# A change to a kernel

A Trainium2 kernel in raw Bass. Each change is traced through the code before it is run; then its result is given, and at the end why.

## The inputs

The reference program's inputs, by name, type and shape:

~~~text
x: float32 [3125, 256]
src: int32 [53125]
dst: int32 [53125]
edge_attr_4: float32 [53125, 4]
edge_attr_8: float32 [53125, 8]
node_vec1: float32 [3125, 1]
L0_gnn_W_sc0: float32 [64, 64]
L0_gnn_W_sc1: float32 [64, 64]
L0_gnn_W_lin1_0: float32 [64, 64]
L0_gnn_W_lin1_1: float32 [64, 64]
L0_gnn_fc_w0: float32 [8, 64]
L0_gnn_fc_w1: float32 [64, 256]
L0_gnn_W_lin2_0: float32 [128, 64]
L0_gnn_W_lin2_1: float32 [128, 64]
L0_ffn_gamma: float32 [256]
L0_ffn_beta: float32 [256]
L0_ffn_Wr: float32 [256, 8]
L0_ffn_br: float32 [8]
L0_ffn_W1: float32 [8, 256, 512]
L0_ffn_b1: float32 [8, 512]
L0_ffn_W2: float32 [8, 512, 256]
L0_ffn_b2: float32 [8, 256]
L1_gnn_W1: float32 [256, 256]
L1_gnn_a_src1: float32 [4, 64]
L1_gnn_a_dst1: float32 [4, 64]
L1_gnn_b1: float32 [256]
L1_gnn_W2: float32 [256, 256]
L1_gnn_a_src2: float32 [4, 64]
L1_gnn_a_dst2: float32 [4, 64]
L1_gnn_b2: float32 [256]
L1_gnn_W3: float32 [256, 256]
L1_gnn_a_src3: float32 [4, 64]
L1_gnn_a_dst3: float32 [4, 64]
L1_gnn_b3: float32 [256]
L1_ffn_W_gat: float32 [256, 16]
L1_ffn_att_src: float32 [4, 4]
L1_ffn_att_dst: float32 [4, 4]
L1_ffn_b_gat: float32 [16]
L1_ffn_ln_gamma: float32 [16]
L1_ffn_ln_beta: float32 [16]
L1_ffn_W1: float32 [4, 256, 512]
L1_ffn_b1: float32 [4, 512]
L1_ffn_W2: float32 [4, 512, 256]
L1_ffn_b2: float32 [4, 256]
L1_ffn_edge_index: int32 [2, 32768]
~~~

## The kernel

This version passes the check below. Parts that the changes do not touch are left out, as marked.

~~~python
import numpy as np
from contextlib import ExitStack
from collections import namedtuple
import concourse.bass as bass
from concourse import mybir
F32 = mybir.dt.float32
BF16 = mybir.dt.bfloat16
I32 = mybir.dt.int32
ALU = mybir.AluOpType
ACT = mybir.ActivationFunctionType
AX = mybir.AxisListType
ds = bass.ds
P = 128
N = 3125
D = 256
# ... lines 16 to 18 left out
G = 4
LAG = 2
# ... lines 21 to 24 left out
Constants = namedtuple("Constants", "ident ident_b ramp ramp_b part before upper ones")
# ... lines 26 to 32 left out
def serial(eng, sem, base=0):
    n = [0]
    def step(ins):
        ins.then_inc(sem, 1)
        n[0] += 1
        eng.wait_ge(sem, base + n[0])
# ... lines 39 to 41 left out
def after(eng, sem, count):
    if not isinstance(count, int) or count > 0:
        eng.wait_ge(sem, count)
# ... lines 45 to 65 left out
class Scope:
# ... lines 67 to 76 left out
    def sb(self, name, shape, dt=F32):
        return self.ctx.enter_context(self.nc.sbuf_tensor(f"{self.name}_{name}", shape, dt))
    def ps(self, name, shape, dt=F32):
        return self.ctx.enter_context(self.nc.psum_tensor(f"{self.name}_{name}", shape, dt))
    def sem(self, name):
        self.used.append(self.nc.alloc_semaphore(f"{self.name}_{name}"))
        return self.used[-1]
    def sems(self, name, n):
        return [self.sem(f"{name}{i}") for i in range(n)]
def make_constants(nc, S):
    c = Constants(
        ident=S.sb("ident", [P, P]), ident_b=S.sb("ident_b", [P, P], BF16),
        ramp=S.sb("ramp", [P, P]), ramp_b=S.sb("ramp_b", [P, P], BF16),
        part=S.sb("part", [P, 1]), before=S.sb("before", [P, P]), upper=S.sb("upper", [P, P]),
        ones=S.sb("ones", [P, 1]))
    with Scope(nc, "const") as L:
        ramp_i = L.sb("ramp_i", [P, P], I32)
        part_i = L.sb("part_i", [P, 1], I32)
        made = L.sem("made")
        chain = L.sem("chain")
        with nc.Block() as block:
# ... lines 98 to 102 left out
            def _(dve):
# ... lines 104 to 108 left out
                link(nc.vector.tensor_copy(c.part[:, :], part_i[:, :]))
                link(nc.vector.tensor_scalar(c.ident[:, :], c.ramp[:, :], c.part[:, :], None, ALU.is_equal))
                link(nc.vector.tensor_scalar(c.before[:, :], c.ramp[:, :], c.part[:, :], None, ALU.is_lt))
                link(nc.vector.tensor_scalar(c.upper[:, :], c.ramp[:, :], c.part[:, :], None, ALU.is_gt))
                link(nc.vector.tensor_copy(c.ident_b[:, :], c.ident[:, :]))
    return c
def sort_edges(nc, C, plan, tag, src, dst, attr, sorted_dram, block_of):
    T, KT, W, g = plan.tiles, plan.out, plan.width, SORT_G
    H = NB + 1
    with Scope(nc, f"sort{tag}") as L:
# ... lines 119 to 134 left out
        loaded, chain, blank, chain2 = L.sem("loaded"), L.sem("chain"), L.sem("blank"), L.sem("chain2")
        oh_made, hist_done = L.sem("oh_made"), L.sem("hist_done")
        def one_hots(s, t):
            nc.vector.tensor_tensor(
                oh_low[s][:, :].rearrange("p (t d) -> p t d", t=g),
                C.ramp_b[:, :].unsqueeze(1).to_broadcast([P, g, P]),
                low[:, ds(t, g)].unsqueeze(2).to_broadcast([P, g, P]), ALU.is_equal)
            return nc.vector.tensor_tensor(
                oh_blk[s][:, :].rearrange("p (t d) -> p t d", t=g),
                C.ramp_b[:, 0:H].unsqueeze(1).to_broadcast([P, g, H]),
                blk[:, ds(t, g)].unsqueeze(2).to_broadcast([P, g, H]), ALU.is_equal)
# ... lines 146 to 200 left out
        with Scope(nc, f"base{tag}") as B:
# ... lines 202 to 212 left out
            bchain, tiles_made, roomy, excl, cmp, summed = (
                B.sem(n) for n in ("chain", "tiles_made", "roomy", "excl", "cmp", "summed"))
            with nc.Block() as block:
# ... lines 216 to 219 left out
                def _(dve):
# ... lines 221 to 237 left out
                    dve.wait_ge(summed, 1)
                    link(nc.vector.tensor_scalar(block_of[0:1, 0:KT], ps2[0:1, 0:KT], -1.0, None, ALU.add))
                @block.tensor
                def _(pe):
# ... lines 242 to 245 left out
                    nc.tensor.matmul(ps2[0:1, 0:KT], C.ones[0:NB, 0:1], begun[0:NB, :],
                                     start=True, stop=True).then_inc(summed, 1)
# ... lines 248 to 256 left out
        oh2, blkT_made, blkT_copied, rows_made, compared, snapped, counted, looked, added, placed, rec_ready, gate = (
            L.sem(n) for n in ("oh2", "blkT_made", "blkT_copied", "rows_made", "compared", "snapped", "counted",
                               "looked", "added", "placed", "rec_ready", "gate"))
        sent = L.sems("sent", RING)
        V = T // g
        with nc.Block() as block:
            @block.vector
            def _(dve):
                def step(u, s, i):
                    if there(u + 1, V):
                        dve.wait_ge(rows_made, u + 2)
                        after(dve, placed, u)
                        for q in range(g):
                            last = nc.vector.scalar_tensor_tensor(
# ... lines 271 to 273 left out
                        last.then_inc(compared, 1)
                    if there(u + 2, V):
                        one_hots((s + 2) % RING, (u + 2) * g).then_inc(oh2, 1)
                    if there(u, V):
                        dve.wait_ge(looked, u * g + 3 * g)
                        for q in range(g):
                            last = nc.vector.scalar_tensor_tensor(
# ... lines 281 to 283 left out
                        last.then_inc(added, 1)
                        dve.wait_ge(added, u + 3)
# ... lines 286 to 288 left out
                dve.sem_inc(added, 2)
# ... lines 290 to 315 left out
            def _(pe):
# ... lines 317 to 323 left out
                def step(u, s, i):
                    s1 = (s + 1) % RING
                    if there(u, V):
                        pe.wait_ge(blkT_copied, u + 1)
                        pe.wait_ge(added, u + 1)
# ... lines 329 to 337 left out
                    if there(u + 1, V):
                        pe.wait_ge(compared, u + 2)
                        for q in range(g):
                            out = row_ps[s1 % 2][:, q * P:(q + 1) * P]
                            nc.tensor.matmul(out, blk128[:, ds((u + 1) * g + q, 1)].to_broadcast([P, P]),
                                             C.ident_b[:, :], start=True, stop=False)
                            mm = nc.tensor.matmul(out, low[:, ds((u + 1) * g + q, 1)].to_broadcast([P, P]),
# ... lines 345 to 355 left out
            def _(pool):
                with pool.Fori(0, V // RING) as i:
                    for s in range(RING):
                        u = i * RING + s
                        pool.wait_ge(placed, u + 1)
                        nc.gpsimd.sem_inc(gate, 1)
                        pool.wait_ge(rec_ready, u + 1)
                        nc.gpsimd.sem_inc(gate, 1)
# ... lines 364 to 369 left out
def loads(eng, sem, pairs):
    for dst, src in pairs:
        eng.dma_start(dst, src).then_inc(sem, 16)
    return 16 * len(pairs)
class Edges:
    def __init__(self, S, tag, plan):
        KT, R = plan.out, plan.rows
# ... lines 377 to 390 left out
def prepare_edges(nc, C, E, tag, rec_dram, rec):
    KT, W, R = E.plan.out, E.plan.width, E.plan.rows
    E.rec3 = rec[:, :].rearrange("p (k w) -> p k w", w=W)
    with Scope(nc, f"prep{tag}") as L:
# ... lines 395 to 402 left out
        got, chain, turned, copied, ended = (L.sem(n) for n in ("got", "chain", "turned", "copied", "ended"))
        with nc.Block() as block:
# ... lines 405 to 411 left out
            def _(pe):
# ... lines 413 to 417 left out
                nc.tensor.transpose(ends_ps[0:4, 0:R], dst_s[0:R, 0:1].to_broadcast([R, 4]), C.ident[0:R, 0:R])
                nc.tensor.transpose(ends_ps[0:4, R:2 * R], dst_s[0:R, 511:512].to_broadcast([R, 4]),
# ... lines 420 to 461 left out
def layer_norm(nc, tag, src, dst, width=D, eps=1e-5, scale=None, shift=None):
    with Scope(nc, f"ln{tag}") as L:
        stats = L.sb("stats", [P, NB * 6])
        mean = L.sb("mean", [P, NB])
        gap = L.sb("gap", [P, NB])
        dev = L.sb("dev", [P, NB])
        counted, var_ready, root, chain, normed = (
            L.sem(n) for n in ("counted", "var_ready", "root", "chain", "normed"))
        s6 = stats[:, :].rearrange("p (b t) -> p b t", t=6)
        with nc.Block() as block:
            @block.vector
            def _(dve):
                link = serial(dve, chain)
                with dve.Fori(0, NB) as b:
                    nc.vector.bn_stats(stats[:, ds(b * 6, 6)], src[:, ds(b * width, width)]).then_inc(counted, 1)
                dve.wait_ge(counted, NB)
                nc.vector.tensor_tensor(mean[:, :], s6[:, :, 1], s6[:, :, 4], ALU.add)
                nc.vector.tensor_tensor(dev[:, :], s6[:, :, 2], s6[:, :, 5], ALU.add)
                link(nc.vector.tensor_tensor(gap[:, :], s6[:, :, 1], s6[:, :, 4], ALU.subtract))
                link(nc.vector.tensor_tensor(gap[:, :], gap[:, :], gap[:, :], ALU.mult))
                link(nc.vector.tensor_scalar(dev[:, :], dev[:, :], 1.0 / width, eps, ALU.mult, ALU.add))
                nc.vector.tensor_scalar(mean[:, :], mean[:, :], 0.5, None, ALU.mult)
                nc.vector.scalar_tensor_tensor(dev[:, :], gap[:, :], 0.25, dev[:, :], ALU.mult,
                                               ALU.add).then_inc(var_ready, 1)
                dve.wait_ge(root, 1)
                link(nc.vector.reciprocal(dev[:, :], dev[:, :]))
                with dve.Fori(0, NB) as b:
                    nc.vector.tensor_scalar(dst[:, ds(b * width, width)], src[:, ds(b * width, width)],
                                            mean[:, ds(b, 1)], dev[:, ds(b, 1)],
                                            ALU.subtract, ALU.mult).then_inc(normed, 1)
                if scale is not None:
                    dve.wait_ge(normed, NB)
                    d3 = dst[:, :].rearrange("p (b d) -> p b d", d=width)
                    link(nc.vector.tensor_tensor(d3, d3, scale.unsqueeze(1).to_broadcast([P, NB, width]), ALU.mult))
                    link(nc.vector.tensor_tensor(d3, d3, shift.unsqueeze(1).to_broadcast([P, NB, width]), ALU.add))
            @block.scalar
            def _(act):
# ... lines 499 to 505 stand in the diff
        z = L.sb("z", [P, NB])
        z8 = L.sb("z8", [P, NB])
        with Scope(nc, "eqn") as M:
            xn = M.sb("xn", [P, NB * D])
            layer_norm(nc, "eq", x, xn)
            w = M.sb("w", [MUL, 4 * MUL])
            xs = M.sb("xs", [P, D])
            xT = M.sb("xT", [MUL, 4 * P])
            row = [M.sb(f"row{s}", [P, D]) for s in range(2)]
            xT_ps = M.ps("xT_ps", [P, 512])
            o_ps = M.ps("o_ps", [P, 512])
            gate, ld, zed, split, turned, copied, made, owned, rowed, chain = (
                M.sem(n) for n in ("gate", "ld", "zed", "split", "turned", "copied", "made", "owned", "rowed", "chain"))
            stored = M.sems("stored", 2)
            with nc.Block() as block:
                @block.sync
                def _(sp):
                    loads(sp, ld, [(w[:, 0:64], a["L0_gnn_W_sc0"]), (w[:, 64:128], a["L0_gnn_W_lin1_0"]),
                                   (w[:, 128:192], a["L0_gnn_W_sc1"]), (w[:, 192:256], a["L0_gnn_W_lin1_1"]),
                                   (z[:, :], a["node_vec1"])])
                @block.vector
                def _(dve):
                    link = serial(dve, chain)
                    dve.wait_ge(ld, 80)
                    w3 = w[:, :].rearrange("p (g k v) -> p g k v", g=2, k=2)
                    link(nc.vector.tensor_scalar(w3[:, :, 0, :], w3[:, :, 0, :], float(np.float32(np.sin(np.pi / 8))),
                                                 None, ALU.mult))
                    nc.vector.tensor_scalar(z8[:, :], z[:, :], MUL ** -0.5, None, ALU.mult).then_inc(zed, 1)
                    dve.wait_ge(zed, 1)
                    def node(b, s, n, before):
                        dve.wait_ge(made, n + 1)
                        o3 = o_ps[:, :].rearrange("p (j k v) -> p j k v", j=4, k=2)
                        xb = x[:, ds(b * D, D)]
                        nc.vector.scalar_tensor_tensor(xb[:, 0:MUL], o3[:, 0, 0, :], z8[:, ds(b, 1)], xb[:, 0:MUL],
                                                       ALU.mult, ALU.add)
# ... lines 541 to 562 left out
                def _(pe):
                    pe.wait_ge(ld, 80)
                    pe.wait_ge(zed, 1)
                    with pe.Fori(0, NB) as b:
                        pe.wait_ge(split, b + 1)
                        pe.wait_ge(copied, b)
                        pe.sem_inc(gate, 1)
                        for j in range(4):
                            mm = nc.tensor.transpose(xT_ps[0:MUL, j * P:(j + 1) * P], xs[:, j * MUL:(j + 1) * MUL],
                                                     C.ident[:, :])
                        mm.then_inc(turned, 1)
                        pe.wait_ge(copied, b + 1)
                        pe.wait_ge(rowed, b)
                        for j in range(4):
                            k = 0 if j == 0 else 2 * MUL
                            mm = nc.tensor.matmul(o_ps[:, j * P:(j + 1) * P], xT[:, j * P:(j + 1) * P],
                                                  w[:, k:k + 2 * MUL], start=True, stop=True)
                        mm.then_inc(made, 1)
                @block.gpsimd
                def _(pool):
                    def store(b, s, n):
                        pool.wait_ge(rowed, n + 1)
                        nc.gpsimd.dma_start(table[ds(b * P, P), 0:D], row[s][:, :]).then_inc(stored[s], 16)
                    with pool.Fori(0, NB // 2) as i:
                        store(i * 2, 0, i * 2)
                        store(i * 2 + 1, 1, i * 2 + 1)
                    store(NB - 1, 0, NB - 1)
                    pool.wait_ge(stored[0], 16 * (NB // 2 + 1))
                    pool.wait_ge(stored[1], 16 * (NB // 2))
        acc = L.sb("acc", [P, NB * 512])
        with Scope(nc, "eqe") as M:
            fc0 = M.sb("fc0", [G * 8, G * MUL])
            fc1 = M.sb("fc1", [2 * MUL, 4 * MUL])
            idx = [M.sb(f"idx{s}", [P, G], I32) for s in range(RING)]
            got = [M.sb(f"got{s}", [P, G * D]) for s in range(RING)]
            attr = [M.sb(f"attr{s}", [P, G * 8]) for s in range(2)]
            attrT = M.sb("attrT", [G * 8, P])
# ... lines 600 to 605 stand in the diff
            w_ps = [M.ps(f"w_ps{s}", [P, 1024]) for s in range(2)]
            sum_ps = [M.ps(f"sum_ps{s}", [P, 512]) for s in range(2)]
# ... lines 608 to 615 stand in the diff
            AHEAD = 4
            with nc.Block() as block:
                @block.sync
                def _(sp):
                    sp.wait_ge(cleared, 2)
                    loads(sp, ld, [(fc0[8 * t:8 * t + 8, MUL * k:MUL * k + MUL], a["L0_gnn_fc_w0"])
                                   for t, k in enumerate((0, 2, 1, 3))]
                          + [(fc1[k * MUL:(k + 1) * MUL, to * MUL:(to + 1) * MUL],
                              a["L0_gnn_fc_w1"][:, w * MUL:(w + 1) * MUL])
                             for k in range(2) for to, w in enumerate((0, 2, 1, 3))])
                @block.gpsimd
                def _(pool):
# ... lines 628 to 635 stand in the diff
                            ALU.mult).then_inc(sized_pool, 1)
                    def step(u, s, i):
                        if there(u + 2, V):
                            s2 = (s + 2) % RING
                            pool.wait_ge(arrived[s2], (i + (1 + (s + 2) // RING)) * (16 * G))
                            after(pool, messaged, (u + 1) * G)
                            size(u + 2, s2)
                        if there(u + 4, V):
                            pool.wait_ge(idxed, u + 5)
                            nc.gpsimd.sem_inc(gate, 1)
                            for t in range(G):
                                nc.gpsimd.indirect_dma_start(
                                    got[s][:, t * D:(t + 1) * D], None, table[:, 0:D],
                                    bass.IndirectOffsetOnAxis(ap=idx[s][:, t:t + 1], axis=0)).then_inc(arrived[s], 16)
                    run_steps(pool, step, V, AHEAD)
                @block.vector
                def _(dve):
                    blks = Blocks(dve, "eqe_blk", block_of)
                    link = serial(dve, chain)
                    nc.vector.memset(acc[:, :], 0.0).then_inc(cleared, 1)
                    dve.wait_ge(cleared, 2)
                    dve.wait_ge(ld, 16 * (G + 8))
                    link(nc.vector.tensor_scalar(fc1[:, :], fc1[:, :], MUL ** -0.5, None, ALU.mult))
# ... lines 659 to 691 stand in the diff
                                dst = acc[:, ds(blks.of[s * G + t] * 512, 512)]
                                nc.vector.tensor_tensor(dst, dst, sum_ps[t % 2][:, :], ALU.add).then_inc(added, 1)
                    dve.sem_inc(added, 2)
                    run_steps(dve, step, V, AHEAD, blks.load)
                @block.scalar
                def _(act):
                    def step(u, s, i):
                        if there(u + 4, V):
                            after(act, turned, u + 3)
                            nc.scalar.activation(attr[s % 2][:, :].rearrange("p (t f) -> p t f", t=G),
                                                 E.rec3[:, ds((u + 4) * G, G), 6:14], ACT.Copy).then_inc(attred, 1)
                            after(act, sized_pool, u + 1)
                            after(act, sized_act, u + 1)
                            nc.scalar.activation(idx[s][:, :], E.src[:, ds((u + 4) * G, G)], ACT.Copy).then_inc(idxed, 1)
                        if there(u + 2, V):
                            s2 = (s + 2) % RING
                            act.wait_ge(arrived[s2], (i + (1 + (s + 2) // RING)) * (16 * G))
                            after(act, messaged, (u + 1) * G)
                            for t in range(G):
                                row = got[s2][:, t * D:(t + 1) * D]
                                to = sized[s % 2][:, t * MSG:(t + 1) * MSG]
                                of = [E.rec3[:, ds((u + 2) * G + t, 1), 2 + c] for c in range(4)]
                                last = nc.scalar.activation(to[:, 0:D], row, ACT.Copy, scale=of[0])
                                for c in range(3):
                                    last = nc.scalar.activation(to[:, (4 + c) * MUL:(5 + c) * MUL], row[:, 0:MUL], ACT.Copy,
                                                                scale=of[1 + c])
                            last.then_inc(sized_act, 1)
                        if there(u + 3, V):
                            act.wait_ge(hidden, u + 4)
                            after(act, weighted, u + 2)
                            nc.scalar.activation(hid[(s + 1) % 2][:, :], hid_ps[:, 0:G * MUL], ACT.Silu,
                                                 scale=8 ** -0.5).then_inc(silued, 1)
                        if there(u + 4, V):
                            act.wait_ge(turned, u + 5)
                            after(act, hidden, u + 4)
                            nc.scalar.activation(attrT[:, :], small_ps[0:G * 8, 0:P], ACT.Copy).then_inc(copied, 1)
                    run_steps(act, step, V, AHEAD)
                @block.tensor
                def _(pe):
                    def ahead(u, s):
                        if there(u + 3, V):
                            pe.wait_ge(copied, u + 4)
                            after(pe, silued, u + 3)
                            for k in range(2):
                                mm = nc.tensor.matmul(hid_ps[:, k * P:(k + 1) * P], fc0[:, k * P:(k + 1) * P],
                                                      attrT[:, :], start=True, stop=True)
                            mm.then_inc(hidden, 1)
                        if there(u + 4, V):
                            pe.wait_ge(attred, u + 5)
                            after(pe, copied, u + 4)
                            nc.tensor.transpose(small_ps[0:G * 8, 0:P], attr[s % 2][:, :],
                                                C.ident[:, :]).then_inc(turned, 1)
                    def step(u, s, i):
                        for t in range(G):
                            if there(u, V):
                                pe.wait_ge(messaged, u * G + (t + 1))
                                pe.wait_ge(added, u * G + (t + 1))
# ... lines 749 to 758 stand in the diff
                                if t % 2 == 0:
                                    after(pe, messaged, u * G + (t + 2))
                                half = slice(t // 2 * MUL, (t // 2 + 1) * MUL)
                                mm = nc.tensor.matmul(w_ps[s % 2][:, t * D:(t + 1) * D],
                                                      hid[s % 2][half, t % 2 * P:(t % 2 + 1) * P], fc1[half, :],
                                                      start=True, stop=True)
                                if t == G - 1:
                                    mm.then_inc(weighted, 1)
                            if t == 1:
                                ahead(u, s)
                    pe.sem_inc(summed, G)
                    pe.wait_ge(ready, 1)
                    pe.wait_ge(ld, 16 * (G + 8))
                    run_steps(pe, step, V, AHEAD)
        with Scope(nc, "eqo") as M:
            w2 = M.sb("w2", [P, 2 * MUL])
            y = M.sb("y", [P, 512])
            yT = M.sb("yT", [P, 512])
            yT_ps = M.ps("yT_ps", [P, 512])
            o_ps = M.ps("o_ps", [P, 512])
            ld, ready, taken, turned, copied, made, mixed_s = (
                M.sem(n) for n in ("ld", "ready", "taken", "turned", "copied", "made", "mixed_s"))
            with nc.Block() as block:
                @block.sync
                def _(sp):
                    w0, w1 = a["L0_gnn_W_lin2_0"], a["L0_gnn_W_lin2_1"]
                    loads(sp, ld, [(w2[:, 0:64], w0),
                                   (w2[0:64, 64:128], w1[64:128, :]), (w2[64:128, 64:128], w1[0:64, :])])
                @block.vector
                def _(dve):
                    dve.wait_ge(ld, 48)
                    k = float(np.float32(np.cos(np.pi / 8))) / np.sqrt(16.0) / np.sqrt(2.0 * MUL)
                    nc.vector.tensor_scalar(w2[:, :], w2[:, :], float(k), None, ALU.mult).then_inc(ready, 1)
                    with dve.Fori(0, NB) as b:
                        dve.wait_ge(made, b + 1)
                        xb = x[:, ds(b * D, D)]
# ... lines 795 to 800 left out
                def _(act):
                    with act.Fori(0, NB) as b:
# ... lines 803 to 806 left out
                        for g in range(2):
                            last = nc.scalar.activation(
                                y[:, 2 * MUL:].rearrange("p (c g u) -> p c g u", g=2, c=3)[:, :, g, :],
                                sums[:, (1 + 3 * g) * MUL:(4 + 3 * g) * MUL].rearrange("p (c u) -> p c u", c=3), ACT.Copy)
                        last.then_inc(taken, 1)
# ... lines 812 to 832 left out
def gating(nc, tag, logits, gates, n):
    with Scope(nc, f"gate{tag}") as L:
# ... lines 835 to 840 left out
        chain, expd, ready, ramped = L.sem("chain"), L.sem("expd"), L.sem("ready"), L.sem("ramped")
# ... lines 842 to 844 left out
        with nc.Block() as block:
# ... lines 846 to 850 left out
            def _(dve):
# ... lines 852 to 854 left out
                link(nc.vector.tensor_tensor(e3, ramp[:, :].unsqueeze(1).to_broadcast([P, n, n]),
                                             ramp[:, :].unsqueeze(2).to_broadcast([P, n, n]), ALU.is_lt))
                link(nc.vector.tensor_reduce(top[:, :], l3, AX.X, ALU.max))
                nc.vector.tensor_tensor(g3, l3, top[:, :].unsqueeze(2).to_broadcast([P, NB, n]),
                                        ALU.subtract).then_inc(ready, 1)
                for e in range(n):
                    for out, op in ((above, ALU.is_gt), (ties, ALU.is_equal)):
                        last = nc.vector.tensor_tensor(
                            out[:, :].rearrange("p (b e f) -> p b e f", e=n, f=n)[:, :, e, :], l3,
                            l3[:, :, e:e + 1].to_broadcast([P, NB, n]), op)
                link(last)
                t3 = ties[:, :].rearrange("p (b k) -> p b k", b=NB)
                link(nc.vector.tensor_tensor(t3, t3, early[:, :].unsqueeze(1).to_broadcast([P, NB, n * n]), ALU.mult))
# ... lines 868 to 873 left out
                link(nc.vector.tensor_tensor(g3, g3, top[:, :].unsqueeze(2).to_broadcast([P, NB, n]), ALU.mult))
# ... lines 875 to 879 left out
def experts(nc, C, tag, xn, x, n, a, w1, b1, w2, b2, wr=None, br=None, gates=None):
    KD, KH = D // P, HID // P
    with Scope(nc, f"moe{tag}") as L:
# ... lines 883 to 887 left out
        with Scope(nc, f"moet{tag}") as M:
# ... lines 889 to 894 left out
            ld, taken, flipped, copied, kept, routed, logged = (
                M.sem(s) for s in ("ld", "taken", "flipped", "copied", "kept", "routed", "logged"))
# ... lines 897 to 942 left out
        with Scope(nc, f"moeb{tag}") as M:
# ... lines 944 to 948 left out
            ld, gate, taken, flipped, copied, made, added = (
                M.sem(s) for s in ("ld", "gate", "taken", "flipped", "copied", "made", "added"))
            with nc.Block() as block:
# ... lines 952 to 963 left out
                def _(dve):
                    with dve.Fori(0, NB) as b:
                        dve.wait_ge(made, b + 1)
                        xb = x[:, ds(b * D, D)]
                        nc.vector.tensor_tensor(xb, xb, o_ps[:, 0:D], ALU.add).then_inc(added, 1)
                @block.tensor
                def _(pe):
                    pe.wait_ge(ld, 16)
                    with pe.Fori(0, NB) as b:
                        pe.wait_ge(taken, b + 1)
                        pe.wait_ge(copied, b)
                        pe.sem_inc(gate, 1)
                        nc.tensor.transpose(t_ps[0:n, 0:P], g_in[:, :], C.ident[:, :]).then_inc(flipped, 1)
                        pe.wait_ge(copied, b + 1)
                        pe.wait_ge(added, b)
                        pe.sem_inc(gate, 1)
# ... lines 980 to 984 left out
        with Scope(nc, f"moee{tag}") as M:
# ... lines 986 to 991 left out
            gelued, up, down, added, done = (
                M.sem(s) for s in ("gelued", "up", "down", "added", "done"))
            ld = M.sems("ld", 2)
            per = groups * KH * 2
            with nc.Block() as block:
# ... lines 997 to 1008 left out
                def _(pe):
                    pe.sem_inc(done, 1)
                    with pe.Fori(0, n // 2) as i:
                        for s in range(2):
# ... lines 1013 to 1025 left out
                            def second_layer(gr):
                                v = s * groups + gr
                                pe.wait_ge(gelued, i * (2 * per) + (v + 1) * KH * 2 + 4)
                                for j in range(BG):
                                    c = v * BG + j
                                    pe.wait_ge(added, i * (2 * groups * BG) + c)
# ... lines 1032 to 1064 left out
                def _(dve):
                    dve.sem_inc(added, 1)
                    with dve.Fori(0, n // 2) as i:
                        for s in range(2):
                            for b in range(NB):
                                c = s * NB + b
                                dve.wait_ge(down, i * (2 * NB) + c + 1)
                                if b == 0:
                                    dve.wait_ge(added, i * (2 * NB) + c + 1)
                                xb = x[:, b * D:(b + 1) * D]
                                nc.vector.scalar_tensor_tensor(
                                    xb, y_ps[c % 2][:, 0:D], gates[:, ds(i * 2 + (b * n + s), 1)], xb,
                                    ALU.mult, ALU.add).then_inc(added, 1)
def turned_one_hots(nc, C, tag, E, lists):
    KT, K = E.plan.out, len(lists)
    with Scope(nc, f"oht{tag}") as L:
# ... lines 1081 to 1083 left out
        rows, copied, compared = L.sem("rows"), L.sem("copied"), L.sem("compared")
        put = L.sems("put", RING)
        n_it = KT * K // (RING * G)
        with nc.Block() as block:
            @block.tensor
            def _(pe):
                pe.sem_inc(copied, RING)
                with pe.Fori(0, n_it) as i:
                    for s in range(RING):
# ... lines 1093 to 1095 left out
                        for t in range(G):
                            mm = nc.tensor.matmul(ps[s][:, t * P:(t + 1) * P],
                                                  columns[:, ds(i * (RING // K * G) + (s // K * G + t), 1)]
                                                  .to_broadcast([P, P]), C.ident_b[:, :], start=True, stop=True)
# ... lines 1100 to 1110 left out
            def _(dve):
                for p in put:
                    dve.sem_inc(p, 16)
                with dve.Fori(0, n_it) as i:
                    for s in range(RING):
# ... lines 1116 to 1118 left out
                        nc.vector.tensor_scalar(oh[s][:, :], row[s][:, :], C.part[:, :], None,
# ... lines 1120 to 1131 left out
def split_bf16(nc, link, src, parts, rest):
    for j, part in enumerate(parts):
        link(nc.vector.tensor_copy(part, src if j == 0 else rest))
        if j < 2:
            link(nc.vector.tensor_tensor(rest, src if j == 0 else rest, part, ALU.subtract))
def segment_softmax(nc, C, tag, E, scores):
    KT, R = E.plan.out, E.plan.rows
    with Scope(nc, f"seg{tag}") as L:
        upto = L.sb("upto", [P, 2048])
        peak = L.sb("peak", [P, 2048])
        chain, leaky, flipped, ends, ended, carried, carry_t, spread, shifted, back, expd = (
            L.sem(n) for n in ("chain", "leaky", "flipped", "ends", "ended", "carried", "carry_t", "spread",
# ... lines 1144 to 1148 left out
        with Scope(nc, f"sega{tag}") as M:
            e_ps = M.ps("e_ps", [P, 2048])
            small = M.ps("small", [P, 512])
            with nc.Block() as block:
                @block.vector
                def _(dve):
# ... lines 1155 to 1174 left out
                    for k, out in ((0, E.out_first), (4, E.out_last)):
                        for h in range(4):
                            part = peak[0:R, h * 512:(h + 1) * 512]
                            last = nc.vector.scalar_tensor_tensor(part, out[0:R, :], carry[0:R, k + h:k + h + 1], part,
                                                                  ALU.add, ALU.max)
                        link(last)
# ... lines 1181 to 1213 left out
def gat_layer(nc, C, S, a, n, E, block_of, h_in, acc, table, oht_src, oht_dst):
    KT, DW = E.plan.out, D + 4
    with Scope(nc, f"gat{n}") as L:
# ... lines 1217 to 1219 left out
        with Scope(nc, f"gatn{n}") as M:
# ... lines 1221 to 1230 left out
            ld, chain, ready, taken, flipped, copied, made, rowed = (
                M.sem(s) for s in ("ld", "chain", "ready", "taken", "flipped", "copied", "made", "rowed"))
            stored = M.sems("stored", 2)
            with nc.Block() as block:
# ... lines 1235 to 1249 left out
                def _(dve):
                    link = serial(dve, chain)
                    dve.wait_ge(ld, 64)
                    p4 = prod[:, :].rearrange("p (k g f) -> p k g f", k=2, g=2)
                    for k in range(2):
                        last = nc.vector.tensor_tensor(p4[:, k, :, :], w3[:, k, 0:D].unsqueeze(1).to_broadcast([P, 2, D]),
                                                       att[:, :].rearrange("p (g f) -> p g f", g=2), ALU.mult)
                    link(last)
                    for k in range(2):
                        last = nc.vector.tensor_reduce(
                            w3[:, k, D:D + 8], prod[:, k * 2 * D:(k + 1) * 2 * D].rearrange("p (g c) -> p g c", c=64),
                            AX.X, ALU.add)
                    last.then_inc(ready, 1)
# ... lines 1263 to 1303 left out
        with Scope(nc, f"gats{n}") as M:
# ... lines 1305 to 1310 left out
            filled, looked, chosen, multed, reduced = (
                M.sem(s) for s in ("filled", "looked", "chosen", "multed", "reduced"))
            came = M.sems("came", RING)
            n_it = KT // (RING * G)
            with nc.Block() as block:
# ... lines 1316 to 1341 left out
                def _(dve):
                    def choose(u, s):
                        nc.vector.tensor_tensor(
                            ohb[s % 2][:, :].rearrange("p (t b) -> p t b", t=G)[:, :, 0:NB],
                            C.ramp[:, 0:NB].unsqueeze(1).to_broadcast([P, G, NB]),
                            E.src_blk[:, ds(u * G, G)].unsqueeze(2).to_broadcast([P, G, NB]),
                            ALU.is_equal).then_inc(chosen, 1)
                    def step(u, s, more=True):
# ... lines 1350 to 1352 left out
                        nc.vector.tensor_tensor(
                            prod[s % 2][:, :].rearrange("p (b h) -> p b h", h=4),
                            r_ps[s][:, 0:G * W].rearrange("p (b h) -> p b h", h=4),
                            ohb[s % 2][:, :].unsqueeze(2).to_broadcast([P, G * (NB + 3), 4]), ALU.mult).then_inc(multed, 1)
# ... lines 1357 to 1374 left out
        with Scope(nc, f"gata{n}") as M:
            idx = [M.sb(f"idx{s}", [P, G], I32) for s in range(RING)]
            got = [M.sb(f"got{s}", [P, G * D]) for s in range(RING)]
            msg = [M.sb(f"msg{s}", [P, G * DW]) for s in range(RING)]
            pick = [M.sb(f"pick{s}", [P, G * P]) for s in range(RING)]
            sum_ps = [M.ps(f"sum_ps{s}", [P, 512]) for s in range(LAG * G)]
            idxed, gate, weighed, copied, summed, added, cleared = (
                M.sem(s) for s in ("idxed", "gate", "weighed", "copied", "summed", "added", "cleared"))
            arrived = M.sems("arrived", RING)
            n_it = KT // (RING * G)
            with nc.Block() as block:
                @block.gpsimd
                def _(pool):
                    with pool.Fori(0, n_it) as i:
                        for s in range(RING):
                            pool.wait_ge(idxed, i * RING + s + 1)
                            nc.gpsimd.sem_inc(gate, 1)
# ... lines 1392 to 1396 left out
                def _(act):
                    with act.Fori(0, n_it) as i:
                        for s in range(RING):
# ... lines 1400 to 1402 left out
                            act.wait_ge(summed, u + 1)
                            nc.scalar.activation(
                                msg[s][:, :].rearrange("p (t f) -> p t f", t=G)[:, :, D:DW],
# ... lines 1406 to 1408 left out
                def _(dve):
                    blks = Blocks(dve, f"gata{n}_blk", block_of)
                    def choose(u, s):
                        dve.wait_ge(summed, u + 1)
                        nc.vector.tensor_tensor(
                            pick[s][:, :].rearrange("p (t d) -> p t d", t=G),
                            C.ramp[:, :].unsqueeze(1).to_broadcast([P, G, P]),
                            E.low[:, ds(u * G, G)].unsqueeze(2).to_broadcast([P, G, P]), ALU.is_equal)
                    def weigh(u, s, t):
                        return nc.vector.tensor_tensor(
                            msg[s][:, t * DW:t * DW + D].rearrange("p (h c) -> p h c", h=4),
                            got[s][:, t * D:(t + 1) * D].rearrange("p (h c) -> p h c", h=4),
                            edge[:, ds(u * (G * 4) + t * 4, 4)].unsqueeze(2).to_broadcast([P, 4, 64]), ALU.mult)
                    def take(u, s, t, blk):
                        dve.wait_ge(added, u * G + (LAG * G + t))
                        dst = acc[:, ds(blk * DW, DW)]
                        nc.vector.tensor_tensor(dst, dst, sum_ps[(s % LAG) * G + t][:, 0:DW], ALU.add).then_inc(added, 1)
                    def step(u, s, arrivals, more=True):
# ... lines 1427 to 1430 left out
                        for t in range(G):
                            if more:
                                last = weigh(u + LAG, f, t)
                            if t == 0:
                                dve.wait_ge(summed, u + RING + 1)
                            take(u, s, t, blks.of[s * G + t])
                        if more:
                            last.then_inc(weighed, 1)
                    nc.vector.memset(acc[:, :], 0.0).then_inc(cleared, 1)
                    dve.sem_inc(weighed, RING)
                    dve.sem_inc(added, LAG * G)
                    dve.wait_ge(cleared, 1)
                    for u in range(LAG):
                        choose(u, u)
                        dve.wait_ge(arrived[u], 16 * G)
                        for t in range(G):
                            last = weigh(u, u, t)
                        last.then_inc(weighed, 1)
# ... lines 1449 to 1456 left out
                def _(pe):
                    pe.sem_inc(summed, RING)
                    with pe.Fori(0, n_it) as i:
                        for s in range(RING):
# ... lines 1461 to 1463 left out
                            pe.wait_ge(added, u * G + G)
                            for t in range(G):
                                mm = nc.tensor.matmul(sum_ps[(s % LAG) * G + t][:, 0:DW], pick[s][:, t * P:(t + 1) * P],
                                                      msg[s][:, t * DW:(t + 1) * DW], start=True, stop=True)
                            mm.then_inc(summed, 1)
def gat_output(nc, a, n, acc, h, x):
    DW = D + 4
    with Scope(nc, f"gato{n}") as L:
# ... lines 1472 to 1474 left out
        ld, chain, squares, root = L.sem("ld"), L.sem("chain"), L.sem("squares"), L.sem("root")
# ... lines 1476 to 1478 left out
        with nc.Block() as block:
# ... lines 1480 to 1483 left out
            def _(dve):
# ... lines 1485 to 1487 left out
                for hd in range(4):
                    c = slice(hd * 64, (hd + 1) * 64)
                    last = nc.vector.tensor_tensor(h3[:, :, c], a3[:, :, c], i3[:, :, hd:hd + 1].to_broadcast([P, NB, 64]),
                                                   ALU.mult)
                link(last)
                dve.wait_ge(ld, 16)
                link(nc.vector.tensor_tensor(h3, h3, bias[:, :].unsqueeze(1).to_broadcast([P, NB, D]), ALU.add))
                if n < 3:
                    link(nc.vector.tensor_scalar(h[:, :], h[:, :], 0.0, None, ALU.max))
                else:
# ... lines 1498 to 1504 left out
                    link(nc.vector.tensor_tensor(h3, h3, norm[:, :].unsqueeze(2).to_broadcast([P, NB, D]), ALU.mult))
# ... lines 1506 to 1511 left out
def router(nc, C, S, a, E, block_of, xn, table, oht_dst, gates):
    KT, F = E.plan.out, 20
    with Scope(nc, "rt") as L:
        dst3 = L.sb("dst3", [P, 3 * NB * 4], BF16)
        with Scope(nc, "rtn") as M:
# ... lines 1517 to 1525 left out
            ld, chain, taken, flipped, copied, made, kept, ready, stored = (
                M.sem(s) for s in ("ld", "chain", "taken", "flipped", "copied", "made", "kept", "ready", "stored"))
            a3 = all_in[:, :].rearrange("p (b f) -> p b f", f=24)
            with nc.Block() as block:
# ... lines 1530 to 1561 left out
                def _(dve):
# ... lines 1563 to 1569 left out
                    for g in range(2):
                        link(nc.vector.tensor_tensor(p3, a3[:, :, 0:16], att[:, g * 16:(g + 1) * 16].unsqueeze(1)
                                                     .to_broadcast([P, NB, 16]), ALU.mult))
# ... lines 1573 to 1577 left out
        msg = L.sb("msg", [P, KT * F])
        edge = L.sb("edge", [P, KT * 4])
        with Scope(nc, "rts") as M:
# ... lines 1581 to 1584 left out
            idxed, gate, looked, taken = (M.sem(s) for s in ("idxed", "gate", "looked", "taken"))
            arrived, came = M.sems("arrived", RING), M.sems("came", RING)
            n_it = KT // (RING * G)
            with nc.Block() as block:
                @block.gpsimd
                def _(pool):
                    with pool.Fori(0, n_it) as i:
                        for s in range(RING):
                            pool.wait_ge(idxed, i * RING + s + 1)
                            nc.gpsimd.sem_inc(gate, 1)
# ... lines 1595 to 1629 left out
                def _(dve):
                    dve.sem_inc(taken, RING)
                    with dve.Fori(0, n_it) as i:
                        for s in range(RING):
                            u = i * RING + s
                            dve.wait_ge(arrived[s], (i + 1) * (16 * G))
                            nc.vector.tensor_copy(msg[:, ds(u * (G * F), G * F)], got[s][:, :])
# ... lines 1637 to 1643 left out
        with Scope(nc, "rta") as M:
            pick = [M.sb(f"pick{s}", [P, G * P]) for s in range(RING)]
            sum_ps = [M.ps(f"sum_ps{s}", [P, 512]) for s in range(RING)]
            chain, ready, picked, summed, added = (M.sem(s) for s in ("chain", "ready", "picked", "summed", "added"))
            m3 = msg[:, :].rearrange("p (k f) -> p k f", f=F)
            e3 = edge[:, :].rearrange("p (k h) -> p k h", h=4)
            n_it = KT // (RING * G)
            with nc.Block() as block:
                @block.vector
                def _(dve):
# ... lines 1654 to 1656 left out
                    for hd in range(4):
                        c = slice(hd * 4, hd * 4 + 4)
                        nc.vector.tensor_tensor(m3[:, :, c], m3[:, :, c], e3[:, :, hd:hd + 1].to_broadcast([P, KT, 4]),
# ... lines 1660 to 1662 left out
                    def choose(u, s):
                        nc.vector.tensor_tensor(
                            pick[s][:, :].rearrange("p (t d) -> p t d", t=G),
                            C.ramp[:, :].unsqueeze(1).to_broadcast([P, G, P]),
                            E.low[:, ds(u * G, G)].unsqueeze(2).to_broadcast([P, G, P]),
                            ALU.is_equal).then_inc(picked, 1)
                    def step(u, s, more=True):
                        if more:
                            choose(u + LAG, (s + LAG) % RING)
                        dve.wait_ge(summed, u + 1)
                        for t in range(G):
                            dve.wait_ge(added, u * G + (t + LAG * G))
                            dst = acc[:, ds(blks.of[s * G + t] * F, F)]
                            nc.vector.tensor_tensor(dst, dst, sum_ps[s][:, t * F:(t + 1) * F], ALU.add).then_inc(added, 1)
                    dve.sem_inc(added, LAG * G)
# ... lines 1678 to 1687 left out
                def _(pe):
                    pe.wait_ge(ready, 1)
                    with pe.Fori(0, n_it) as i:
                        for s in range(RING):
                            u = i * RING + s
                            pe.wait_ge(picked, u + 1)
                            pe.wait_ge(added, u * G + (LAG - 1) * G)
                            for t in range(G):
                                mm = nc.tensor.matmul(sum_ps[s][:, t * F:(t + 1) * F], pick[s][:, t * P:(t + 1) * P],
                                                      msg[:, ds((u * G + t) * F, F)], start=True, stop=True)
                            mm.then_inc(summed, 1)
        with Scope(nc, "rto") as M:
# ... lines 1700 to 1704 left out
            ld, chain = M.sem("ld"), M.sem("chain")
# ... lines 1706 to 1708 left out
            with nc.Block() as block:
# ... lines 1710 to 1716 left out
                def _(dve):
# ... lines 1718 to 1720 left out
                    for hd in range(4):
                        c = slice(hd * 4, hd * 4 + 4)
                        last = nc.vector.tensor_tensor(g3[:, :, c], a3[:, :, c], i3[:, :, hd:hd + 1].to_broadcast([P, NB, 4]),
                                                       ALU.mult)
                    link(last)
                    dve.wait_ge(ld, 48)
                    link(nc.vector.tensor_tensor(g3, g3, rows[:, 0:16].unsqueeze(1).to_broadcast([P, NB, 16]), ALU.add))
# ... lines 1728 to 1736 left out
def load_nodes(nc, x_in, x):
    full = N // P
    with Scope(nc, "nodes") as L:
        zeroed, got = L.sem("zeroed"), L.sem("got")
# ... lines 1741 to 1751 left out
def store_nodes(nc, x, out):
    full = N // P
    with Scope(nc, "out") as L:
        put = L.sem("put")
# ... lines 1756 to 1816 left out
def load_rows(nc, tag, rows, vectors):
    with Scope(nc, f"rows{tag}") as L:
        ld = L.sem("ld")
# ... lines 1820 to 1857 left out
~~~

## The check

Each version is built for the chip and then run in the instruction-level simulator with its race detector on. The run must end, and the outputs must be finite and agree with the reference within bounds. A version can fail by a data race, a semaphore race, a deadlock, NaN or inf, wrong values, a read of memory that it has not written, or a refusal by the build. The simulator fills memory that was never written with NaN and refuses most reads of bytes that still belong to an earlier tile.

## Change 1, to the kernel above

~~~diff
--- before.py
+++ after.py
@@ -499,7 +499,7 @@
                 act.wait_ge(var_ready, 1)
                 nc.scalar.activation(dev[:, :], dev[:, :], ACT.Sqrt).then_inc(root, 1)
 MUL = 64
-MSG = 10 * MUL
+MSG = 8 * MUL
 def equivariant_layer(nc, C, S, a, E, block_of, x, table):
     KT = E.plan.out
     with Scope(nc, "eq") as L:
@@ -600,6 +600,7 @@
             hid = [M.sb(f"hid{s}", [2 * MUL, G * MUL]) for s in range(2)]
             pick = [M.sb(f"pick{s}", [P, G * P]) for s in range(2)]
             sized = [M.sb(f"sized{s}", [P, G * MSG]) for s in range(2)]
+            of_d = [M.sb(f"of_d{s}", [P, G * 3 * MUL]) for s in range(2)]
             msg = [M.sb(f"msg{s}", [P, G * MSG]) for s in range(2)]
             small_ps = M.ps("small_ps", [P, 512])
             hid_ps = M.ps("hid_ps", [P, 512])
@@ -608,8 +609,8 @@
             ld, ready, chain, idxed, attred, turned, copied, hidden, silued, weighted = (
                 M.sem(n) for n in ("ld", "ready", "chain", "idxed", "attred", "turned", "copied", "hidden", "silued",
                                    "weighted"))
-            sized_act, sized_pool, messaged, summed, added, gate, cleared = (
-                M.sem(n) for n in ("sized_act", "sized_pool", "messaged", "summed", "added", "gate", "cleared"))
+            sized_act, sized_pool, d_added, messaged, summed, added, gate, cleared = (
+                M.sem(n) for n in ("sized_act", "sized_pool", "d_added", "messaged", "summed", "added", "gate", "cleared"))
             arrived = M.sems("arrived", RING)
             V = KT // G
             n_it = V // RING
@@ -628,8 +629,7 @@
                     nc.gpsimd.memset(fc0[:, :], 0.0).then_inc(cleared, 1)
                     def size(v, s):
                         nc.gpsimd.tensor_tensor(
-                            sized[s % 2][:, :].rearrange("p (t f) -> p t f", t=G)[:, :, 7 * MUL:].rearrange(
-                                "p t (c u) -> p t c u", c=3),
+                            of_d[s % 2][:, :].rearrange("p (t c u) -> p t c u", t=G, c=3),
                             got[s][:, :].rearrange("p (t f) -> p t f", t=G)[:, :, MUL:].rearrange(
                                 "p t (c u) -> p t c u", c=3),
                             E.rec3[:, ds(v * G, G), 3:6].unsqueeze(3).to_broadcast([P, G, 3, MUL]),
@@ -659,33 +659,43 @@
                     nc.vector.tensor_scalar(fc1[:, 3 * MUL:], fc1[:, 3 * MUL:], 3 ** -0.5, None,
                                             ALU.mult).then_inc(ready, 1)
                     dve.wait_ge(ready, 1)
-                    def message_a(s):
+                    def add_d(s, c):
+                        d = sized[s % 2][:, :].rearrange("p (t f) -> p t f", t=G)[:, :, 7 * MUL:]
+                        p4 = of_d[s % 2][:, :].rearrange("p (t c u) -> p t c u", t=G, c=3)
+                        nc.vector.tensor_tensor(d, p4[:, :, 0, :] if c == 1 else d, p4[:, :, c, :],
+                                                ALU.add).then_inc(d_added, 1)
+                    def message_ad(s):
                         nc.vector.tensor_tensor(
-                            msg[s % 2][:, :].rearrange("p (t f) -> p t f", t=G)[:, :, 0:MUL],
-                            w_ps[s % 2][:, :].rearrange("p (t f) -> p t f", t=G)[:, :, 0:MUL],
-                            sized[s % 2][:, :].rearrange("p (t f) -> p t f", t=G)[:, :, 0:MUL], ALU.mult)
+                            msg[s % 2][:, :].rearrange("p (t g u) -> p t g u", t=G, u=MUL)[:, :, 0::7],
+                            w_ps[s % 2][:, :].rearrange("p (t g u) -> p t g u", t=G, u=MUL)[:, :, 0::3],
+                            sized[s % 2][:, :].rearrange("p (t g u) -> p t g u", t=G, u=MUL)[:, :, 0::7], ALU.mult)
                     def message(s, t):
-                        part = slice(t * MSG + MUL, (t + 1) * MSG)
+                        part = slice(t * MSG + MUL, (t + 1) * MSG - MUL)
                         nc.vector.tensor_tensor(
-                            msg[s % 2][:, part].rearrange("p (g c u) -> p g c u", g=3, c=3),
-                            w_ps[s % 2][:, t * D + MUL:(t + 1) * D].rearrange("p (g u) -> p g u", g=3).unsqueeze(2)
-                            .to_broadcast([P, 3, 3, MUL]),
-                            sized[s % 2][:, part].rearrange("p (g c u) -> p g c u", g=3, c=3),
+                            msg[s % 2][:, part].rearrange("p (g c u) -> p g c u", g=2, c=3),
+                            w_ps[s % 2][:, t * D + MUL:t * D + 3 * MUL].rearrange("p (g u) -> p g u", g=2).unsqueeze(2)
+                            .to_broadcast([P, 2, 3, MUL]),
+                            sized[s % 2][:, part].rearrange("p (g c u) -> p g c u", g=2, c=3),
                             ALU.mult).then_inc(messaged, 1)
                     def step(u, s, i):
                         if there(u + 1, V):
+                            dve.wait_ge(sized_pool, u + 2)
+                            add_d(s + 1, 1)
                             after(dve, summed, (u + 1) * G)
                             nc.vector.tensor_tensor(
                                 pick[(s + 1) % 2][:, :].rearrange("p (t d) -> p t d", t=G),
                                 C.ramp[:, :].unsqueeze(1).to_broadcast([P, G, P]),
                                 E.low[:, ds((u + 1) * G, G)].unsqueeze(2).to_broadcast([P, G, P]), ALU.is_equal)
+                            dve.wait_ge(d_added, u * 2 + 3)
+                            add_d(s + 1, 2)
                             dve.wait_ge(weighted, u + 2)
                             dve.wait_ge(sized_act, u + 2)
-                            dve.wait_ge(sized_pool, u + 2)
-                            message_a(s + 1)
                         for t in range(G):
                             if there(u + 1, V):
                                 message(s + 1, t)
+                                if t == 0:
+                                    dve.wait_ge(d_added, u * 2 + 4)
+                                    message_ad(s + 1)
                             if there(u, V):
                                 dve.wait_ge(summed, u * G + (t + 1 + G))
                                 dve.wait_ge(added, u * G + (t + 2))
@@ -749,10 +759,7 @@
                                 lhs = pick[s % 2][:, t * P:(t + 1) * P]
                                 m = msg[s % 2][:, t * MSG:(t + 1) * MSG]
                                 o = sum_ps[t % 2]
-                                nc.tensor.matmul(o[:, :], lhs, m[:, 0:512], start=True, stop=False)
-                                nc.tensor.matmul(o[:, 7 * MUL:], lhs, m[:, 8 * MUL:9 * MUL], start=False, stop=False)
-                                mm = nc.tensor.matmul(o[:, 7 * MUL:], lhs, m[:, 9 * MUL:], start=False, stop=True)
-                                mm.then_inc(summed, 1)
+                                nc.tensor.matmul(o[:, :], lhs, m, start=True, stop=True).then_inc(summed, 1)
                             if there(u + 2, V):
                                 if t == 0:
                                     pe.wait_ge(silued, u + 3)
~~~

### Trace

1. The diff, in order.
   - `MSG` goes from 640 to 512 columns per tile, which resizes `sized` and `msg`.
   - `of_d` (2 buffers, [P, 768]) is new, and so is the semaphore `d_added`.
   - Pool's `size` writes `of_d` instead of columns 448 on of `sized`.
   - On DVE, `add_d` folds the three parts into group 7 of `sized`.
   - `message_a`, issued before tile 0's message, becomes `message_ad` (groups 0 and 7), issued after `message(s + 1, 0)`.
   - `message` now covers groups 1 to 6, and the `sized_pool` wait moves to the top of the step.
   - On PE, three matmuls per tile become one over all 512 columns, with the `summed` increment on it.

2. Space. `sized` and `msg` are four buffers that each lose 4·128·4 = 2048 B per partition, 8192 B in all. `of_d` adds 2·768·4 = 6144 B. The total shrinks, so this closes.

3. Shapes and meaning.
   - ACT writes `to[:, 0:D]`, groups 0 to 3, and `(4 + c) * MUL`, groups 4 to 6. Group 7 is written only by `add_d`.
   - `add_d(.., 1)` computes part 0 + part 1, and `add_d(.., 2)` computes d + part 2, so the full sum is formed.
   - In `message_ad`, `0::7` over 8 groups gives 0 and 7. `0::3` over the 4 groups of `w_ps` gives 0 and 3. These are the old weights for those groups.
   - `message` takes columns 64 to 448 = 2·3·64 and weight groups 1 and 2, which also match.
   - There is one PSUM input per DVE instruction, within the PSUM page of the Trainium skill (at most one tensor input from PSUM).
   - The matmul output is 512 fp32, exactly one bank, and a single start/stop matmul replaces the group. The values would be right if every read were ordered.

4. Does `d_added` count correctly? At u = -1, `add_d` brings it to 1 and the wait is u*2+3 = 1. The second `add_d` gives 2 and the wait is u*2+4 = 2. At u = 0 the waits are 3 and 4, against counts 3 and 4. For a middle u = 10 they are 23 and 24, and 11 earlier batches gave 22, so they are met in turn. The last trip skips both together under `there(u + 1, V)`. Both RAW pairs (d, then `message_ad`) carry waits.

5. Can Pool overwrite `of_d` too early? It writes batch u+2 after `after(pool, messaged, (u + 1) * G)`. At u = 0 that is 4, meaning message 3 of batch 0 has completed. Both `add_d` of batch 0 precede it on DVE and were waited for through `d_added`. ACT's rewrite of `sized` uses the same count, and `message_ad` of the batch lies before message 1 in DVE's strict FIFO. No early write is possible.

6. Can PE overwrite `w_ps` while `message_ad` reads both of its banks? For batch u+2 in the same buffer, t = 0 waits `messaged` >= u*G+2. At u = 0 that is 2, message 1 of batch 0, issued after `message_ad`. At t = 2 the count is 4. This holds. `msg` itself is rewritten after `summed` >= (u+1)*G. With the initial G this means every sum of batch u-1 is finished, so that holds too.

7. Who tells PE that groups 0 and 7 of `msg` are written? `message_ad` carries no increment. DVE's order for batch u+1 is `message(s + 1, 0)` (messaged +1), `dve.wait_ge(d_added, u * 2 + 4)`, `message_ad(s + 1)`, then the add of batch u tile 0, message 1, and so on. PE's sum of a batch's tile 0 reads `m = msg[..., 0:512]` after only `pe.wait_ge(messaged, u * G + (t + 1))` and `pe.wait_ge(added, u * G + (t + 1))`.

8. Steady state, batch 1 tile 0 (PE u = 1). `messaged` >= 5 is met by `message(1, 0)`, before `message_ad(1)`. `added` >= 5 with 2 preset needs three adds: tile 2 of batch 0. DVE issues that add in step 0 after `message_ad` for batch 1, so its completion on the FIFO stands behind the write. For a middle batch 10, `added` >= 41 needs 39 adds, tile 2 of batch 9, again later than `message_ad` for batch 10. The last batch has the same relation. The `added` wait covers all of these.

9. First batch, PE u = 0, t = 0. `messaged` >= 1 is met when `message(0, 0)` completes. `added` >= 1 is met at once, because `dve.sem_inc(added, 2)` runs before `run_steps`. DVE is in step -1, where `there(u, V)` is false, so no add stands between. Thus neither wait covers `message_ad` for batch 0.

10. Could an earlier PE wait cover it?
    - In PE step -1 the weights of batch 1 use `after(pe, messaged, u * G + (t + 2))`: at t = 0 the count is -2, at t = 2 it is 0, and both are skipped by `after`.
    - `silued` >= 2, `copied` >= 3 and `attred` >= 4 come from ACT steps -2 and -1. The ACT waits there on `messaged` are for (u+1)*G <= 0 and are skipped.
    - The weights section of PE step 0 stands after the tile 0 sum.
    - `summed` is incremented by PE, not waited for by it.

    Nothing downstream of `message_ad` reaches PE before this matmul.

11. Tile 1 of batch 0 waits `messaged` >= 2, from message 1 issued after `message_ad`, so it is ordered. Only tile 0 of batch 0 is exposed. The former code issued `message_a` before `message(s + 1, 0)`, so the first increment stood behind it. The new position loses that order. The body of `run_steps` is left out; the waits `u + 2`, `u + 4` and the `after` guards imply warm-up steps down to u = -4.

12. Weighing. The matmul of batch 0 tile 0 is released by the very instruction ahead of `message_ad`. It reads columns 0:64 and 448:512 of `msg[0]`, which DVE is then writing or has yet to write. The missing order holds on every schedule. Those bytes may also still be unwritten, giving an uninitialised read or NaN, but two unordered accesses to the same SBUF bytes is what a race detector is expected to report first. The forecast is a data race on `msg[0]`.

Verdict before the run: it fails with a data race (chance of passing: 5 in 100).

### Result

The version failed with a data race.

~~~text
RaceCondition: Single-core race (core 0)
READ(eqe_msg0) without proper synchronization with prior op WRITE(eqe_msg0) which is DVE instruction #1752, but this READ is only synchronized with DVE instructions through #1751.
Prior Instruction I-2132 : DVE TensorTensor wait:S[eqe_d_added]>=2 out=[dt.float32@eqe_msg0_set:[[2048, 128], [512, 4], [448, 2], [1, 64]]] in=[dt.float32@eqe_w_ps0_set:[[1024, 128], [256, 4], [192, 2], [1, 64]], dt.float32@eqe_sized0_set:[[2048, 128], [512, 4], [448, 2], [1, 64]]] op=AluOpType.mult 
Current Instruction I-3857 :  PE Matmult wait:S[eqe_added]>=1 out=[dt.float32@eqe_sum_ps0_set:[[512, 128], [1, 512]]] in=[dt.float32@eqe_msg0_set:[[2048, 128], [1, 512]], dt.float32@eqe_pick0_set:[[512, 128], [1, 128]]] start_tensor_calc=True stop_tensor_calc=True tile_size=(128, 128) tile_position=(0, 0)  update:S[eqe_summed]++1
~~~

## Trying a fix

Steps 7 to 11 found it: DVE #1752 is `message_ad` for batch 0 (`d_added` >= 2), and the PE read of `eqe_msg0`, with `added` >= 1, is covered only through #1751, `message(s + 1, 0)`. Issuing `message_ad` first puts its write behind every `messaged` count.

~~~diff
--- before.py
+++ after.py
@@ -693,8 +693,8 @@
                         for t in range(G):
                             if there(u + 1, V):
-                                message(s + 1, t)
                                 if t == 0:
                                     dve.wait_ge(d_added, u * 2 + 4)
                                     message_ad(s + 1)
+                                message(s + 1, t)
                             if there(u, V):
                                 dve.wait_ge(summed, u * G + (t + 1 + G))
~~~

The first `messaged` increment now follows `message_ad` on DVE, as it followed `message_a` before the change, so PE's count of 1 covers all 512 columns. No count changes, and both `d_added` increments are already issued before the wait for `u * 2 + 4`, so no deadlock arises. The guards on `of_d`, `sized` and `w_ps` still stand behind later messages. The remaining risk is a second fault that the race hid, which the walk through the counts does not show. Chance of passing: 91 in 100.

The patched version passed the check.

The pass confirms the missing order: with `message_ad` ahead of `message(s + 1, 0)`, both writes precede tile 0's increment. The patch cures the fault; the patched version was not run on a chip. It gives up issuing tile 0's message between the second `add_d` and its wait. In the text before the run, "behind every `messaged` count" holds for batch 0; for a later batch, only counts that include an increment of that batch or a later one cover its `message_ad`.

## Why change 1 failed

The rule that decides the case is in the message: a wait covers DVE's work only up to the instruction whose increment it counted. Before the change, `message_a(s + 1)` was issued before `message(s + 1, 0)`, so its write stood ahead of tile 0's increment. The Trainium skill's big-picture page calls unsynced access between independent engines a real hazard, so a chip could read columns not yet written (not run).

The trace in hindsight. The forecast was right. Steps 7 and 9 decided it: `message_ad` "carries no increment", and for batch 0 tile 0 both PE waits are met without it. Step 10 rightly found no other path, since the `messaged` counts in PE step -1 are -2 and 0 and are skipped.

Step 8 recounts correctly: `added` >= 5 needs three adds and >= 41 needs 39, both behind the matching `message_ad`.

The result settles step 12's doubt between an unwritten read and a race. Step 11 drew the warm-up range from guards, because the body of `run_steps` is left out; the waits printed in the message fit u = -1 for DVE and u = 0 for PE. The patched version passed with the order of the two calls as its only change.

To carry over. When a change moves a producer behind the instruction whose increment used to cover it, check the consumer's first trip with the preset semaphore values, where a second wait that covers later trips may already be met.
